# A change to a kernel

A Trainium2 kernel in Tile. Each change is traced through the code before it is run; then its result is given, and at the end why.

## The inputs

From the reference program:

~~~python
kernel_name = 'mk_perceiver_d2_seqx_r4_8e91da'
~~~

The reference program's inputs, by name, type and shape:

~~~text
x: float32 [32, 64, 256]
ctx_1024: float32 [32, 1601, 256]
mask_BxS2_ik0: int32 [32, 1601]
L0_xattn_wq: float32 [256, 256]
L0_xattn_bq: float32 [256]
L0_xattn_wk: float32 [256, 256]
L0_xattn_bk: float32 [256]
L0_xattn_wv: float32 [256, 256]
L0_xattn_bv: float32 [256]
L0_xattn_wo: float32 [256, 256]
L0_xattn_bo: float32 [256]
L0_attn_basis_q: float32 [32, 256]
L0_attn_phase_q: float32 [256, 32]
L0_attn_amp_q: float32 [256, 32]
L0_attn_basis_k: float32 [32, 256]
L0_attn_phase_k: float32 [256, 32]
L0_attn_amp_k: float32 [256, 32]
L0_attn_basis_v: float32 [32, 256]
L0_attn_phase_v: float32 [256, 32]
L0_attn_amp_v: float32 [256, 32]
L0_attn_basis_o: float32 [32, 256]
L0_attn_phase_o: float32 [256, 32]
L0_attn_amp_o: float32 [256, 32]
L0_ffn_Wg: float32 [256, 1]
L0_ffn_Wq: float32 [256, 256]
L0_ffn_Wk: float32 [256, 256]
L0_ffn_Wv: float32 [256, 256]
L0_ffn_Wo: float32 [256, 256]
L1_xattn_q_w: float32 [256, 256]
L1_xattn_q_b: float32 [256]
L1_xattn_k_w: float32 [256, 256]
L1_xattn_k_b: float32 [256]
L1_xattn_v_w: float32 [256, 256]
L1_xattn_v_b: float32 [256]
L1_attn_ln_gamma: float32 [256]
L1_attn_ln_beta: float32 [256]
L1_attn_w_qkv: float32 [256, 3072]
L1_attn_w_out: float32 [1024, 256]
L1_attn_log_temp: float32 [1]
L1_ffn_Wq: float32 [256, 512]
L1_ffn_bq: float32 [512]
L1_ffn_bn_gamma: float32 [64]
L1_ffn_bn_beta: float32 [64]
L1_ffn_sub_key0: float32 [32, 32]
L1_ffn_sub_key1: float32 [32, 32]
L1_ffn_expert_down: float32 [256, 256]
L1_ffn_expert_up: float32 [256, 256]
~~~

## The kernel

This version passes the check below. Parts that the changes do not touch are left out, as marked.

~~~python
import math
from contextlib import ExitStack
import concourse.bass as bass
import concourse.tile as tile
from concourse import bass_isa, mybir
from concourse._compat import with_exitstack
from concourse.masks import make_identity
F32 = mybir.dt.float32
F32R = mybir.dt.float32r
BF16 = mybir.dt.bfloat16
I32 = mybir.dt.int32
AF = mybir.ActivationFunctionType
ALU = mybir.AluOpType
AX = mybir.AxisListType
PSUM = bass.MemoryType.PSUM
DRAM = bass.MemoryType.DRAM
P = 128
NB, NQ, D = 32, 64, 256
NT = NB * NQ // P
NTOK = NB * NQ
NG = NB // 4
NK = 1601
NCH = (NK + P - 1) // P
NKP = NCH * P
# ... lines 25 to 34 left out
def drain(steps):
# ... lines 36 to 40 left out
class Kernel:
    def __init__(self, ctx, tc, ins, out):
# ... lines 43 to 45 left out
        self.const = ctx.enter_context(tc.tile_pool(name="const", bufs=1))
        self.X = self.const.tile([P, NT, D], F32, tag="X", name="X")
        self.ident = self.const.tile([P, P], F32, tag="ident", name="ident")
# ... lines 49 to 53 left out
        self.sc = ctx.enter_context(tc.tile_pool(name="sa1_sc", bufs=1))
        keep = ctx.enter_context(tc.tile_pool(name="keep", bufs=1, space=DRAM))
# ... lines 56 to 58 left out
        self.mh = self.const.tile([P, NT], F32, tag="mh", name="mh")
# ... lines 60 to 184 left out
    def biases(self, wp, n, which):
        b = self.WNAMES[n][3]
        got = []
        for x in which:
# ... lines 189 to 191 left out
            else:
                got.append(self.load_cols(wp, full, 2, f"b{x}{n}"))
        return got
    def stream_setup(self, wp, bg, bank):
        nc, ins = self.nc, self.ins
        self.wo = self.load_weight(wp, "L0_xattn_wo")
        self.bo = self.load_row(wp, ins["L0_xattn_bo"], D, "bo0")
        for n, x in ((0, "v"), (1, "q"), (1, "k"), (1, "v")):
            dict(q=self.bq, k=self.bk, v=self.bv)[x].extend(self.biases(wp, n, x))
        yield
        self.wT = wp.tile([P, D], F32, tag="wT", name="wT")
        self.woT = wp.tile([NH, D], F32, tag="woT", name="woT")
        self.basT = wp.tile([P, 2, P], F32, tag="basT", name="basT")
        ph = bg.tile([P, 2, 4 * NH], F32, tag="kz", name="ph")
        am = bg.tile([P, 2, 4 * NH], F32, tag="pT", name="am")
        bas = bg.tile([P, D], F32, tag="kT", name="bas")
        for i, x in enumerate("qkvo"):
            sl = slice(i * NH, (i + 1) * NH)
            self.load_natural(ph[:, :, sl], ins[f"L0_attn_phase_{x}"])
            self.load_natural(am[:, :, sl], ins[f"L0_attn_amp_{x}"])
            nc.sync.dma_start(bas[sl], ins[f"L0_attn_basis_{x}"])
# ... lines 213 to 222 stand in the diff
            nc.gpsimd.memset(self.blk[h, h], 1.0)
        self.blkb = wp.tile([P, P], BF16, tag="blkb", name="blkb")
        nc.vector.tensor_copy(self.blkb, self.blk)
        yield
        self.eye = wp.tile([P, NQ], F32, tag="eye", name="eye")
        nc.vector.tensor_tensor(self.eye, self.ident[:, :64], self.ident[:, 64:], ALU.add)
# ... lines 229 to 234 left out
        self.tri = wp.tile([P, NQ], F32, tag="tri", name="tri64")
        for h in (slice(0, 64), slice(64, P)):
            nc.vector.tensor_copy(self.tri[h], tri[h, h])
        yield
        self.v2 = wp.tile([P, 4, 8, 32], F32, tag="v2", name="v2")
        nc.gpsimd.memset(self.v2, 0.0)
        nc.gpsimd.memset(self.v2[:, :, :, 16:17], 1.0)
# ... lines 242 to 246 left out
        tp = bank("set_wt")
# ... lines 248 to 251 left out
        tp = bank("set_wo")
# ... lines 253 to 259 left out
        tp = bank("set_bt")
# ... lines 261 to 266 left out
        for c0 in (0, half):
            n = min(half, NK - c0)
            mi = bg.tile([NB, half], I32, tag="kz", name=f"mi{c0}")
# ... lines 270 to 272 left out
            mf = bg.tile([NB, half], BF16, tag="pT", name=f"mf{c0}")
# ... lines 274 to 276 left out
    def temperature(self):
        nc, sc = self.nc, self.sc
# ... lines 279 to 282 left out
        temp = yield from self.exact_exp(sc, lt, "sa1_ex")
# ... lines 284 to 293 left out
        self.temp = temp
# ... lines 295 to 309 left out
            t = bg.tile([P, D], F32, tag="sp", name=f"sa1_{x}_t")
# ... lines 311 to 315 left out
    def weight_pieces(self, which):
        if which == "L1_attn_w_qkv":
            return [
                (self.ins[which][i * P : (i + 1) * P, c : c + 256], self.wid[i, :, c : c + 256])
                for i in range(2) for c in range(0, 3 * INNER, 256)
            ]
        return [
            (
                self.ins[which][i * P : (i + 1) * P, :], self.wod[:, i, :]
# ... lines 325 to 327 left out
    def weight_max(self, bg, which, got):
        nc = self.nc
        for i, (src, _) in enumerate(self.weight_pieces(which)):
            shape = [P] + list(src.shape)[1:]
            w = bg.tile(shape, F32, tag="sp", name=f"{which}_a{i}")
            nc.sync.dma_start(w, src)
            for _ in range(4):
                yield
            nc.vector.tensor_reduce(
                got[:, i : i + 1], w, AX.X, ALU.max,
# ... lines 338 to 347 stand in the diff
        nc = self.nc
        for i, (src, dst) in enumerate(self.weight_pieces(which)):
            shape = [P] + list(src.shape)[1:]
            w = bg.tile(shape, F32, tag="sp", name=f"{which}_b{i}")
# ... lines 352 to 354 left out
            r = bg.tile(shape, BF16, tag="spr", name=f"{which}_r{i}")
            nc.gpsimd.tensor_scalar(w, w, self.wscale[which][1], MAGIC, ALU.mult, ALU.add)
            yield
            yield
            nc.vector.tensor_scalar(r, w, MAGIC, 127.0, ALU.subtract, ALU.min)
# ... lines 360 to 363 left out
    def twice_normed(self, small, bg, t):
        nc = self.nc
        h = bg.tile([P, D], F32, tag="sp", name=f"sa1_h{t}")
        for i, src in enumerate((self.X[:, t, :], h)):
# ... lines 368 to 388 left out
    def stream(self):
        nc, tc, ins = self.nc, self.tc, self.ins
        with ExitStack() as ctx:
            def pool(tag, bufs=1, **kw):
                return ctx.enter_context(tc.tile_pool(name=f"st_{tag}", bufs=bufs, **kw))
            wp = pool("wp")
# ... lines 395 to 400 left out
            small = pool("s", 4)
            work = pool("w", 2)
# ... lines 403 to 419 left out
            def bank(name):
                banks[0] += 1
                banks[1] ^= 1
                return ps_m.tile([P, 512], F32, tag=f"mm{banks[1]}", name=name)
# ... lines 424 to 523 left out
            def finish(n, t):
                name = f"xa{n}_{t}"
                raw = bg.tile([P, 8, NQ], F32, tag="fraw", name=f"{name}_raw")
                nc.scalar.copy(raw, acc)
                yield
                yield
                o = yield from heads_out(raw, name, "f")
                nc.vector.tensor_tensor(o, o, self.bv[n], ALU.add)
                x = self.X[:, t, :]
# ... lines 533 to 536 left out
                oT = yield from flipped(o, name, "f")
                ao = bank(f"{name}_ao")
# ... lines 539 to 541 left out
                    )
                nc.vector.tensor_tensor(o, ao[:, :D], self.bo, ALU.add)
# ... lines 544 to 609 stand in the diff
                    yield
                    o = yield from heads_out(raw, f"{name}_{g}_{t}")
                    oT = yield from flipped(o, f"{name}_{g}_{t}")
                    yield from out(t, oT)
            def values(g, name, xT, w, cols):
                vp = bank(f"{name}_v{g}").rearrange("p (b n) -> p b n", n=P)
# ... lines 616 to 625 left out
                nc.scalar.copy(
                    self.v2[:, :, :, :16], vp.rearrange("p b (a d) -> p b a d", d=16)
                )
            def self0(g):
# ... lines 630 to 645 left out
                qT = bg.tile([P, 2, 2 * P], F32, tag="qf", name=f"sa0_qT{g}")
# ... lines 647 to 654 left out
                kT = bg.tile([P, 2, 2 * P], F32, tag="kT", name=f"sa0_kT{g}")
# ... lines 656 to 675 left out
            def ffn0(g):
# ... lines 677 to 684 left out
                def two(tag):
                    return small.tile([P, 2], F32, tag=f"ff_{tag}", name=f"ff0_{tag}{g}")
# ... lines 687 to 709 left out
                own, rank = two("own"), two("rank")
# ... lines 711 to 728 left out
                mask = wide("mask", BF16)
# ... lines 730 to 735 left out
                qT = bg.tile([P, 2, 2 * P], F32, tag="qf", name=f"ff0_qT{g}")
# ... lines 737 to 739 left out
                kT = bg.tile([P, 2, 2 * P], F32, tag="kT", name=f"ff0_kT{g}")
# ... lines 741 to 758 left out
            seq = []
# ... lines 760 to 770 left out
            def load(i, raw=None):
                if raw is None:
                    raw = inp.tile([P, 2, KG], F32, tag="raw", name=f"raw{i}", bufs=3)
                for b, k0, n, o in spans(i):
                    nc.sync.dma_start(
                        raw[:, :, o : o + n],
                        ins["ctx_1024"][b % NB, :, k0 : k0 + n].rearrange(
                            "(c p) n -> p c n", p=P
                        ),
                    )
                return raw
            def split(i):
                raw, n = raws.pop(i), 2 * width(i)
                hi = inp.tile([P, 2, KG], F32R, tag="chi", name=f"chi{i}", bufs=3)
                lo = inp.tile([P, 2, KG], F32R, tag="clo", name=f"clo{i}", bufs=3)
                nc.scalar.copy(hi[:, :, :n], raw[:, :, :n])
                (nc.vector if i < 2 else nc.gpsimd).tensor_tensor(
# ... lines 788 to 794 stand in the diff
                    for r in range(3 if g < 5 else 2)
                ]
                for g in range((NCH + 1) // 2)
            ]
            for ring in vring:
# ... lines 800 to 828 stand in the diff
                        ks[:, :, :, o : o + n],
                    )
            def weight(n, x):
                p, tag, k = (inp, "raw", 3) if n else (bg, ("kz", "pT")[x - 1], 1)
                raw = p.tile([P, 2, D], F32, tag=tag, name=f"wraw{n}_{x}", bufs=k)
                self.load_natural(raw, ins[self.WNAMES[n][x]])
                return raw
# ... lines 836 to 841 stand in the diff
                turn = len(seq) // 2
                def keys(i):
                    m = 2 * width(i)
                    hi, lo = parts[i]
                    n = layer(seq[i][0][0])
                    for b, _ in seq[i]:
                        if b not in kds:
                            kds[b] = dkv.tile([3, D, NKP], BF16, tag="kd", name=f"kd{b}")
                        keyed[b] = keyed.get(b, 0) + 1
                    r = work.tile([P, 2, KG], F32, tag="kr", name=f"kr{i}")
                    kp = bank(f"kp{i}").rearrange("p (c n) -> p c n", c=2)
# ... lines 853 to 861 left out
                    for oc in range(2):
                        nc.vector.tensor_scalar(
                            r[:, oc, :m], kp[:, oc, :m], self.bk[n][:, oc : oc + 1], None,
# ... lines 865 to 872 stand in the diff
                    w_ = width(i)
                    (b, c), (b1, _) = seq[i]
                    ring = vring[c // 2]
                    v = ring[(b if b == b1 else b // 2) % len(ring)]
                    for j, (b, c) in enumerate(seq[i]):
                        vs[b, c] = v[:, j]
                    vp = bank(f"vp{i}").rearrange("p (i d) -> p i d", i=2)
                    for i1 in range(2):
                        o = slice(i1 * w_, (i1 + 1) * w_)
# ... lines 882 to 889 left out
                    nc.scalar.copy(
                        v[:w_, :, :, :16], vp[:w_].rearrange("p c (h d) -> p c h d", d=16)
                    )
                    return 12 * D
# ... lines 894 to 917 stand in the diff
                        fetched(i + 3)
                        fetched(i + 4)
# ... lines 920 to 923 left out
            mms = [wp.tile([P, 2, 3], BF16, tag=f"mm{r}", name=f"mm_{r}") for r in range(4)]
            for mm in mms:
                nc.gpsimd.memset(mm[:, :, 0:1], 1.0)
            def fetch(u):
                b, q4 = divmod(u, 4)
                while keyed.get(b, 0) < NCH:
                    made[0] += next(proj)
                tick(b)
                first, NA = (1, 98) if layer(b) == 0 else (0, 99)
                k = kp_.tile([P, 4, NKE], BF16, tag="kst", name=f"kst{u}")
                for s, part in enumerate(PARTS):
                    nc.sync.dma_start(
                        k[s : 96 : 6],
                        kds[b][part, 64 * q4 : 64 * q4 + 64, :NKE].rearrange("(h d) n -> d h n", d=16),
# ... lines 938 to 943 left out
            def tokens(u):
                b, q4 = divmod(u, 4)
                return qsts[b // 4], 4 * q4, slice((b % 4) * NQ, (b % 4 + 1) * NQ)
            def maxima(u):
# ... lines 948 to 950 left out
                mx = small.tile([P, 2, 4], F32, tag="mx", name=f"mx{u}")
                mm = mms[u % 4]
                for p in range(2):
                    for g, (k0, n) in enumerate(NATGROUPS):
                        sp = ps_n.tile([P, 512], F32, tag="sp", name=f"sp{u}_{p}_{g}")
# ... lines 956 to 969 left out
                rp = ps_t.tile([P, 512], F32, tag="tp", name=f"rp{u}")
# ... lines 971 to 980 left out
            def probabilities(u, i):
# ... lines 982 to 984 left out
                two = min(2, NCH - 2 * i)
                m = min(P, NK - 2 * i * P)
                sp = ps_t.tile([P, 2, 4, NQ], F32, tag="tp", name=f"tp{u}_{i}")
# ... lines 988 to 997 left out
            def weighted(u, i, e):
                b, q4 = divmod(u, 4)
                slot = 2 * q4 + b % 2
                for c in range(2 * i, min(2 * i + 2, NCH)):
                    m = min(P, NK - c * P)
                    for h in range(4):
                        nc.tensor.matmul(
                            acc[32 * h : 32 * h + 17, slot, :], vs[b, c][:m, 4 * q4 + h, :],
                            e[:m, c - 2 * i, h, :], start=(c == 0), stop=(c == NCH - 1),
                        )
            NU = 2 * NB * 4
            proj = projections()
            made = [0]
            def keys_values(target, slack=0.0):
                while made[0] < target * PER_BATCH and (
                    banks[0] < 2 or made[0] < (target - slack) * PER_BATCH
                ):
                    got = next(proj, None)
                    if got is None:
                        return
                    made[0] += got
            ends, spare, groups, current = [], [], [], []
            def prepare():
# ... lines 1021 to 1027 stand in the diff
                for queue in (ends, spare):
                    while queue:
                        n, t, steps = queue[0]
                        if next(steps, True) is None:
                            return
                        queue.pop(0)
                        if n == 1:
                            spare.append((2, t, self.twice_normed(small, bg, t)))
                        elif n == 0 and t % 2 == 1:
                            g = t // 2
                            groups.append((128 + 16 * g - 2, self0(g)))
                            groups.append((128 + 16 * g - 1, ffn0(g)))
            def group_step():
                while current or groups:
                    if not current:
                        groups.sort(key=lambda x: x[0])
                        current.append(groups.pop(0)[1])
                    if next(current[0], True) is None:
                        return
                    current.pop()
            raws = {0: load(0)}
# ... lines 1049 to 1068 left out
            steps = queries(0, 0)
# ... lines 1070 to 1093 left out
            for u in range(NU):
                b, q4 = divmod(u, 4)
                if u in (2, 3, 4):
                    self.load_x(1 << (u - 1), 1 << (u - 1))
                if u in (8, 132):
                    spare.append((2, 0, prepare() if u == 8 else self.affine_grids(bg)))
                if u % 16 == 1 and u + 15 < NU:
                    groups.append((u + 15, queries(*divmod((u + 15) // 16, NG))))
                if u + 2 < NU and u + 2 not in ksts:
                    fetch(u + 2)
                nat = maxima(u + 1) if u + 1 < NU else iter(())
                for i in range(4):
                    for _ in range((3, 3, 3, 0)[i]):
                        next(nat, None)
                    for done in late:
                        weighted(*done)
                        if done[1] == 6 and done[0] % 8 == 7:
                            n, t = divmod(done[0] // 8, NT)
                            ends.append((n, t, finish(n, t)))
# ... lines 1113 to 1124 stand in the diff
                    pass
            for done in late:
                weighted(*done)
            ends.append((1, NT - 1, finish(1, NT - 1)))
# ... lines 1129 to 1140 stand in the diff
        m2 = pool.tile([P, 1], F32, tag="gr_m", name=f"{name}_m")
        f = pool.tile([P, 1], F32, tag="gr_f", name=f"{name}_f")
        c = pool.tile([P, 1], F32, tag="gr_c", name=f"{name}_c")
        s = pool.tile([P, 1], F32, tag=f"{name}_s", name=f"{name}_s")
        inv = pool.tile([P, 1], F32, tag=f"{name}_i", name=f"{name}_i")
        nc.vector.tensor_scalar(m2, m, 1e-8, None, ALU.max)
# ... lines 1147 to 1157 stand in the diff
        return drain(self.grid_steps(pool, m, name))
    def times(self, pool, a, b, name):
        t = pool.tile([P, 1], F32, tag=name, name=name)
        self.nc.vector.tensor_tensor(t, a, b, ALU.mult)
        return t
# ... lines 1163 to 1167 left out
    def exact_exp(self, pool, x, name):
# ... lines 1169 to 1175 left out
        nc.vector.tensor_scalar(n, n, MAGIC, None, ALU.subtract)
# ... lines 1177 to 1188 left out
    def l1_self(self, one, qk):
        nc, tc, sc = self.nc, self.tc, self.sc
        temp = self.temp
        with ExitStack() as ctx:
            keep = ctx.enter_context(tc.tile_pool(name="sa1_keep", bufs=1))
            small = ctx.enter_context(tc.tile_pool(name="sa1_small", bufs=2))
            psum = ctx.enter_context(tc.tile_pool(name="sa1_ps", bufs=1, space=PSUM))
            wout = keep.tile([P, 8, D], BF16, tag="wout", name="sa1_wout")
            v2 = keep.tile([P, NB, 512], BF16, tag="v2", name="sa1_v2")
# ... lines 1198 to 1207 left out
            def two(name, tags=(0, 1, 2, 3)):
# ... lines 1209 to 1211 left out
            def whole(name, shape, dt=F32):
                return fl.tile(shape, dt, tag=name.split("@")[0], name=f"sa1_{name}")
# ... lines 1214 to 1216 left out
            for i in range(2):
                nc.sync.dma_start(wi[:, i, :], self.wid[i])
            nc.sync.dma_start(h[:, 15:, :], self.hd[:, 15:, :])
# ... lines 1220 to 1226 stand in the diff
                r = whole(f"hr@{g}", [P, 4, D], BF16)
                b = whole(f"hb@{g}", [P, 4, D], BF16)
                nc.scalar.activation(y, h[:, 4 * g : 4 * g + 4, :], AF.Identity, scale=i_h)
                nc.vector.tensor_scalar(r, y, MAGIC, MAGIC, ALU.add, ALU.subtract)
                nc.vector.tensor_tensor(b, y, r, ALU.is_lt)
                tp = two(f"sa1_ht{g}").rearrange("p (c i n) -> p c i n", c=2, n=P)
                for cc in range(2):
                    for i in range(4):
                        x = slice(cc * P, (cc + 1) * P)
# ... lines 1236 to 1242 left out
                nc.scalar.copy(dst[:, 0], tp[:, 0])
# ... lines 1244 to 1246 left out
            def qkv(n, name):
# ... lines 1248 to 1273 left out
                return t, v2[:, 2 * b2 : 2 * b2 + 2, :]
            mx = sc.tile([P, 48], F32, tag="mxq", name="sa1_mxq")
            steps = self.pk_setup(one, two)
            for n in range(48):
                t, _ = qkv(n, "sa1_m")
                nc.vector.tensor_reduce(
                    mx[:, n : n + 1], t, AX.XY, ALU.max, apply_absolute_value=True
                )
                if n % 2:
                    next(steps, None)
# ... lines 1284 to 1290 stand in the diff
            def scaled(n, x, k, c, share):
                t = whole(f"fi@s{n}", list(x.shape))
                if n % share == share - 1:
# ... lines 1294 to 1297 left out
            def floored(t, dst):
                nc.vector.tensor_scalar(dst, t, MAGIC, MAGIC, ALU.add, ALU.subtract)
# ... lines 1300 to 1311 left out
            def dots(t, name, tags=(0, 1, 2, 3)):
                d = two(name, tags).rearrange("p (j a k) -> p j a k", j=2, k=NQ)
                for p in range(8):
                    for b2 in range(2):
                        n = slice(b2 * NQ, (b2 + 1) * NQ)
                        for j in range(2):
                            r = slice(64 * j, 64 * j + 64)
# ... lines 1319 to 1323 left out
            mx = sc.tile([P, NT], F32, tag="mxd", name="sa1_mxd")
            for t in range(NT):
                d = dots(t, f"sa1_dm{t}")
# ... lines 1327 to 1333 stand in the diff
            k2 = self.times(sc, self.times(sc, sq, i_d, "sa1_k2a"), temp, "sa1_k2")
            rows = rz.rearrange("p t j a -> p t (j a)")
            held = {0: dots(0, "sa1_dq0", (0, 1))}
            for t in range(NT + 2):
                if t + 1 < NT:
                    held[t + 1] = dots(t + 1, f"sa1_dq{t + 1}", (0, 1))
                if t < NT:
# ... lines 1341 to 1344 left out
                    top = small.tile([P, 16], F32, tag="top", name=f"sa1_top{t}")
                    tr = small.tile([P, 16], F32, tag="tr", name=f"sa1_topr{t}")
                    tb = small.tile([P, 16], F32, tag="tb", name=f"sa1_topb{t}")
                    tn = small.tile([P, 16], BF16, tag="tn", name=f"sa1_topn{t}")
                    nc.scalar.activation(y, d, AF.Identity, scale=k2)
                    nc.vector.tensor_reduce(top, d, AX.X, ALU.max)
                    nc.vector.tensor_scalar(r, y, MAGIC, MAGIC, ALU.add, ALU.subtract)
                    nc.vector.tensor_scalar(top, top, k2, None, ALU.mult)
                    nc.vector.tensor_tensor(b, y, r, ALU.is_lt)
# ... lines 1354 to 1360 left out
                if 1 <= t <= NT:
                    r, b, tn = held[t - 1]
                    u = two(f"sa1_u{t - 1}", (2, 3)).rearrange("p (j a k) -> p j a k", j=2, k=NQ)
                    for j in range(2):
                        a = slice(8 * j, 8 * j + 8)
                        nc.tensor.matmul(u[:, j], self.identb, r[:, a], start=True, stop=False)
                        nc.tensor.matmul(u[:, j], negb, b[:, a], start=False, stop=False)
                        nc.tensor.matmul(
                            u[:, j], self.identb,
                            tn[:, a].unsqueeze(2).to_broadcast([P, 8, NQ]),
# ... lines 1371 to 1373 left out
                    nc.scalar.activation(et, u.rearrange("p j a k -> p (j a) k"), AF.Exp, scale=s_d)
                    half = whole(f"half@{t}", [P, 16, NQ // 2])
                    part = whole(f"part@{t}", [P, 16, NQ // 4])
# ... lines 1377 to 1379 left out
                    nc.gpsimd.tensor_tensor(
                        part, half[:, :, : NQ // 4], half[:, :, NQ // 4 :], ALU.add
                    )
# ... lines 1383 to 1389 stand in the diff
                if t < NT:
                    et = e(t).rearrange("p (a k) -> p a k", k=NQ)
# ... lines 1392 to 1397 left out
                    nc.gpsimd.tensor_tensor(
                        x_, et, rows[:, t].unsqueeze(2).to_broadcast([P, 16, NQ]), ALU.mult
                    )
                    nc.vector.tensor_scalar(rf, xf, MAGIC, MAGIC, ALU.add, ALU.subtract)
                    nc.vector.tensor_tensor(bf, xf, rf, ALU.is_lt)
                    held[t] = r, b
                if 1 <= t <= NT:
                    r, b = held[t - 1]
                    tp = two(f"sa1_tp{t - 1}", (0, 1)).rearrange(
# ... lines 1407 to 1420 left out
                if t >= 2:
                    aT = held.pop(t - 2)
                    ox = two(f"sa1_ox{t - 2}", (2, 3)).rearrange(
                        "p (x m n) -> p x m n", x=2, n=P
                    )
                    for mm in range(4):
                        for b2 in range(2):
                            for j in range(2):
                                for x in range(2):
                                    r_ = slice(64 * x, 64 * x + 64)
                                    n = mm * P + j * 64
                                    nc.tensor.matmul(
                                        ox[64 * j : 64 * j + 64, x, mm, 64 * b2 : 64 * b2 + 64],
                                        v2[r_, 2 * (t - 2) + b2, n : n + 64],
# ... lines 1435 to 1438 left out
                    nc.vector.tensor_reduce(
                        mx[:, t - 2 : t - 1], ox, AX.X, ALU.max, apply_absolute_value=True
# ... lines 1441 to 1447 stand in the diff
            mf = sc.tile([P, NT // 4], F32, tag="mxf", name="sa1_mxf")
            fps = []
            last = None
            for t in range(NT + 1):
# ... lines 1452 to 1459 left out
                if last:
                    n, dst = t - 1, last[1]
                    floored(last[0], dst.rearrange("p c n -> p (c n)"))
                    if n % 4 == 0:
                        fps.append(two(f"sa1_fp{n}").rearrange("p (t d) -> p t d", d=D))
# ... lines 1465 to 1469 left out
                    if n % 4 == 3:
                        nc.vector.tensor_reduce(
                            mf[:, n // 4 : n // 4 + 1], fps[-1], AX.XY, ALU.max,
                            apply_absolute_value=True,
# ... lines 1474 to 1480 stand in the diff
            for g in range(4):
                y = whole(f"{'y' if g < 3 else 'fi'}@f{g}", [P, 4, D])
                for i in (slice(0, 2), slice(2, 4)) if g == 0 else (slice(0, 4),):
                    nc.scalar.activation(y[:, i], fps[g][:, i], AF.Identity, scale=k4)
                ys.append(y)
            def add(t, n):
# ... lines 1487 to 1489 left out
                nc.vector.tensor_scalar(r, y, MAGIC, MAGIC, ALU.add, ALU.subtract)
                nc.vector.tensor_tensor(b, y, r, ALU.is_lt)
                nc.vector.tensor_tensor(r, r, b, ALU.subtract)
                x = self.X[:, t : t + n, :]
                nc.vector.scalar_tensor_tensor(x, r, s_f, x, ALU.mult, ALU.add)
            return self.pk_front(ctx, qk, add, two)
# ... lines 1496 to 1498 left out
    def pk_setup(self, one, psum):
        nc, ins, NKEY = self.nc, self.ins, self.NKEY
        def tile(name, shape):
            return one.tile(shape, F32, tag=name, name=f"pk_{name}")
# ... lines 1503 to 1545 left out
        tp = psum("pk_kt")
# ... lines 1547 to 1549 left out
        tp = psum("pk_dt")
# ... lines 1551 to 1565 left out
    def pk_front(self, ctx, qk, add, two):
        nc, tc = self.nc, self.tc
        small = ctx.enter_context(tc.tile_pool(name="pk_fs", bufs=2))
        work = ctx.enter_context(tc.tile_pool(name="pk_fw", bufs=2))
        flat = qk.rearrange("p t s a n -> p (t s a n)").bitcast(F32)
        hT = flat[:, : 2 * NTOK].rearrange("p (c n) -> p c n", c=2)
        qT = flat[:, 2 * NTOK : 6 * NTOK].rearrange("p (c n) -> p c n", c=4)
# ... lines 1573 to 1656 left out
        def one(name):
            return small.tile([P, 1], F32, tag=name, name=f"pk_{name}")
# ... lines 1659 to 1683 left out
    def l1_ffn(self, hT, qT, G):
        nc, tc = self.nc, self.tc
        NE, NKEY, PAD, SENT, HIT = self.NE, self.NKEY, self.PAD, self.SENT, self.HIT
        with ExitStack() as ctx:
            big = ctx.enter_context(tc.tile_pool(name="pk_big", bufs=1))
            small = ctx.enter_context(tc.tile_pool(name="pk_small", bufs=2))
            work = ctx.enter_context(tc.tile_pool(name="pk_w", bufs=2))
# ... lines 1691 to 1696 left out
            def bank(name, tag):
                return psum.tile([P, 512], F32, tag=tag, name=name, bufs=1 + (tag in "bce"))
# ... lines 1699 to 1730 left out
            def scores(t):
                sp = bank(f"pk_sp{t}", "b")
# ... lines 1733 to 1832 left out
            raws, nps, ws, prs, wps, aTs, ops = {}, {}, {}, {}, {}, {}, {}
# ... lines 1834 to 1896 left out
    def run(self):
        self.stream()
        with self.tc.tile_pool(name="pk_one", bufs=1) as one, self.tc.manual_schedule():
# ... lines 1900 to 1926 left out
~~~

## The check

Each version is built for the chip and then run in the instruction-level simulator with its race detector on. The run must end, and the outputs must be finite and agree with the reference within bounds. A version can fail by a data race, a semaphore race, a deadlock, NaN or inf, wrong values, a read of memory that it has not written, or a refusal by the build. The simulator fills memory that was never written with NaN and refuses most reads of bytes that still belong to an earlier tile. Tile gives a tile its slot at its first write; tiles of one tag take their slots in the order in which the code first writes them, while other ready work may be reordered; a deadlock over slots is found when the kernel is built. The race detector takes semaphore waits and drains, with what follows from them, as order. Queue order serves between TensorE's matmuls and transposes, except in the row-tile case below; on another engine it does not order a compute instruction's write after an earlier compute instruction's read, whatever the distance. It also counts as data races, when nothing orders them, two engines on one PSUM bank and 32-partition quadrant, reads included; two matmuls from different row tiles of one tiling mode into one bank and quadrant; and two Pool instructions in which different Q7 cores both read or both write the same 16 partitions, the cores being counted from each operand's start partition. A wait on an engine's compute instruction covers its earlier compute instructions. Most reads of SBUF or PSUM bytes last written under another tensor's name are refused, padding included.

## Change 1, to the kernel above

~~~diff
--- before.py
+++ after.py
@@ -213,10 +213,12 @@
             yield
         self.wff = [self.load_weight(wp, f"L0_ffn_W{x}") for x in "qkvo"]
         self.wg = self.load_cols(wp, ins["L0_ffn_Wg"].rearrange("n o -> (n o)"), 2, "wg")
-        self.own = wp.tile([P, 8], F32, tag="own", name="own")
+        self.own = wp.tile([P, 4], F32, tag="own", name="own")
+        own8 = bg.tile([P, 8], F32, tag="o", name="own8")
         nc.vector.tensor_reduce(
-            self.own, self.ident.rearrange("p (h d) -> p h d", d=16), AX.X, ALU.add
+            own8, self.ident.rearrange("p (h d) -> p h d", d=16), AX.X, ALU.add
         )
+        nc.vector.tensor_tensor(self.own, own8[:, :4], own8[:, 4:], ALU.add)
         self.blk = wp.tile([P, P], F32, tag="blk", name="blk")
         nc.gpsimd.memset(self.blk, 0.0)
         for h in (slice(0, 64), slice(64, P)):
@@ -338,10 +340,9 @@
                 apply_absolute_value=True,
             )
         yield
-    def weight_grid(self, which, got):
-        m = self.all_max(self.sc, got, f"{which}_am")
-        for _ in range(6):
-            yield
+    def weight_grid(self, which, got, bank):
+        m = self.all_max(self.sc, got, f"{which}_am", bank)
+        yield
         self.wscale[which] = yield from self.grid_steps(self.sc, m, f"{which}_g")
         yield
     def weight_round(self, bg, which):
@@ -544,66 +545,74 @@
                 nc.vector.tensor_tensor(x, x, o, ALU.add)
                 yield
             def attention(g, name, qT, kT, mask, out):
-                def own_keys(t, c):
-                    kz = bg.tile([P, 2, 8, NQ], F32, tag="kz", name=f"{name}_kz{g}_{t}_{c}")
-                    for b in range(2):
-                        nc.gpsimd.tensor_tensor(
-                            kz[:, b],
-                            kT[:, c, (2 * t + b) * NQ : (2 * t + b + 1) * NQ]
-                            .unsqueeze(1).to_broadcast([P, 8, NQ]),
-                            self.own.unsqueeze(2).to_broadcast([P, 8, NQ]), ALU.mult,
-                        )
+                def own_keys(t):
+                    kz = bg.tile([P, 2, 2, 4, NQ], F32, tag="kz", name=f"{name}_kz{g}_{t}")
+                    for c in range(2):
+                        for b in range(2):
+                            n = 2 * t + b
+                            nc.gpsimd.tensor_tensor(
+                                kz[:, c, b],
+                                kT[:, c, n * NQ : (n + 1) * NQ]
+                                .unsqueeze(1).to_broadcast([P, 4, NQ]),
+                                self.own.unsqueeze(2).to_broadcast([P, 4, NQ]), ALU.mult,
+                            )
                         yield
                     return kz
                 for t in range(2):
                     e = bg.tile([P, 2, 8, NQ], F32, tag="e", name=f"{name}_e{g}_{t}")
-                    kz = yield from own_keys(t, 0)
-                    for c in range(2):
-                        sp = bank(f"{name}_s{g}_{t}_{c}").rearrange("p (h k) -> p h k", k=NQ)
+                    kz = yield from own_keys(t)
+                    yield
+                    for s in range(2):
+                        sp = bank(f"{name}_s{g}_{t}_{s}").rearrange(
+                            "p (c h k) -> p c h k", c=2, k=NQ
+                        )
                         if mask is not None:
                             nc.tensor.matmul(
-                                sp, self.blkb,
+                                sp.rearrange("p c h k -> p (c h) k"), self.blkb,
                                 mask[:, t, :].unsqueeze(1).to_broadcast([P, 8, NQ]),
                                 start=True, stop=False,
                             )
-                        for b in range(2):
-                            n = 2 * t + b
-                            nc.tensor.matmul(
-                                sp[64 * b : 64 * b + 64], qT[:, c, n * NQ : (n + 1) * NQ],
-                                kz[:, b].rearrange("p h k -> p (h k)"),
-                                start=mask is None, stop=True,
-                            )
-                        mx = small.tile([P, 8], F32, tag="mx8", name=f"{name}_mx{g}_{t}_{c}")
+                        for c in range(2):
+                            for b in range(2):
+                                n = 2 * t + b
+                                r = slice(64 * (s ^ b), 64 * (s ^ b) + 64)
+                                nc.tensor.matmul(
+                                    sp[64 * b : 64 * b + 64, c].rearrange("p h k -> p (h k)"),
+                                    qT[r, c, n * NQ : (n + 1) * NQ],
+                                    kz[r, c, b].rearrange("p h k -> p (h k)"),
+                                    start=mask is None, stop=mask is None or c == 1,
+                                )
+                        sp = sp.rearrange("p c h k -> p (c h) k")
+                        mx = small.tile([P, 8], F32, tag="mx8", name=f"{name}_mx{g}_{t}_{s}")
                         nc.vector.tensor_reduce(mx, sp, AX.X, ALU.max)
                         nc.vector.tensor_tensor(
-                            e[:, c], sp, mx.unsqueeze(2).to_broadcast([P, 8, NQ]), ALU.subtract
+                            e[:, s], sp, mx.unsqueeze(2).to_broadcast([P, 8, NQ]), ALU.subtract
                         )
                         yield
-                        nc.scalar.activation(e[:, c], e[:, c], AF.Exp)
-                        if c == 0:
-                            kz = yield from own_keys(t, 1)
+                        nc.scalar.activation(e[:, s], e[:, s], AF.Exp)
                     yield
                     pT = bg.tile([P, 8, P], F32, tag="pT", name=f"{name}_pT{g}_{t}")
-                    for c in range(2):
-                        tp = bank(f"{name}_tp{g}_{t}_{c}").rearrange("p (a n) -> p a n", n=P)
+                    for s in range(2):
+                        tp = bank(f"{name}_tp{g}_{t}_{s}").rearrange("p (a n) -> p a n", n=P)
                         for pp in range(4):
                             nc.tensor.transpose(
                                 tp[:, pp, :],
-                                e[:, c, 2 * pp : 2 * pp + 2, :].rearrange("p j k -> p (j k)"),
+                                e[:, s, 2 * pp : 2 * pp + 2, :].rearrange("p j k -> p (j k)"),
                                 self.ident,
                             )
-                        nc.scalar.copy(pT[:, 4 * c : 4 * c + 4, :], tp)
+                        nc.scalar.copy(pT[:, 4 * s : 4 * s + 4, :], tp)
                         yield
                     av = bank(f"{name}_av{g}_{t}").rearrange("p (s q) -> p s q", q=NQ)
                     for b in range(2):
                         for q4 in range(4):
                             for hh in range(4):
-                                p, j = (4 * q4 + hh) // 2, hh % 2
+                                j = hh % 2
                                 r = slice(64 * j, 64 * j + 64)
+                                pp = 4 * (q4 % 2 ^ b) + 2 * (q4 // 2) + hh // 2
                                 nc.tensor.matmul(
                                     av[32 * hh : 32 * hh + 32, 2 * q4 + b, :],
-                                    self.v2[r, 2 * t + b, p, :],
-                                    pT[r, p, 64 * b : 64 * b + 64], start=True, stop=True,
+                                    self.v2[r, 2 * t + b, (4 * q4 + hh) // 2, :],
+                                    pT[r, pp, 64 * b : 64 * b + 64], start=True, stop=True,
                                 )
                     raw = bg.tile([P, 8, NQ], F32, tag="kz", name=f"{name}_raw{g}_{t}")
                     nc.scalar.copy(raw, av)
@@ -788,7 +797,7 @@
                     lo[:, :, :n], raw[:, :, :n], hi[:, :, :n].bitcast(F32), ALU.subtract
                 )
                 return hi, lo
-            kds, vs, ksts, cuts, wanted = {}, {}, {}, [], []
+            kds, vs, ksts, cuts, loads = {}, {}, {}, [], []
             vring = [
                 [
                     vp_.tile([P, 2, 16, 17], F32, tag=f"v{g}_{r}", name=f"v{g}_{r}")
@@ -800,29 +809,36 @@
                 for v in ring:
                     nc.gpsimd.memset(v[:, :, :, 16:17], 1.0)
             def tick(b=-1):
+                while b < 0 and loads:
+                    loads.pop(0)()
+                left = 2
                 for one in list(cuts):
-                    while next(one[1], True) is None:
-                        if one[0] > b:
+                    work = one[1] != "store"
+                    if one[0] > b and work:
+                        if left == 0:
+                            continue
+                        left -= 1
+                    while True:
+                        one[1] = next(one[2], None)
+                        if one[1] is None:
+                            cuts.remove(one)
+                        if one[1] is None or one[0] > b:
                             break
-                    else:
-                        cuts.remove(one)
-                while b < 0 and wanted:
-                    wanted.pop(0)()
             def upper(x):
                 return x.bitcast(BF16).rearrange("p c (n t) -> p c n t", t=2)[:, :, :, 1]
             def parted(i, x, quick):
                 m = 2 * width(i)
                 ks = work.tile([P, 3, 2, KG], BF16, tag="ks", name=f"ks{i}")
                 eng = nc.vector if quick else nc.gpsimd
-                yield
+                yield "work"
                 x = x[:, :, :m]
                 nc.scalar.copy(ks[:, 0, :, :m], upper(x))
                 eng.tensor_tensor(x, x, upper(x), ALU.subtract)
                 eng.tensor_tensor(ks[:, 2, :, :m], x, upper(x), ALU.subtract)
                 if not quick:
-                    yield
+                    yield "work"
                 nc.scalar.copy(ks[:, 1, :, :m], upper(x))
-                yield
+                yield "store"
                 for b, k0, n, o in spans(i):
                     nc.sync.dma_start(
                         kds[b][:, :, k0 : k0 + n].rearrange("s (c p) n -> p s c n", p=P),
@@ -836,6 +852,7 @@
             def cut(raw, n, x):
                 return self.split_fp32r(wp, raw, f"w{n}_{x}", f"w{x}")
             keyed = {}
+            NEVER = 2 * NB
             def projections():
                 parts = {0: split(0)}
                 wk, wv = cut(wraw.pop(), 0, 1), None
@@ -865,8 +882,7 @@
                             ALU.add,
                         )
                     steps = parted(i, r, i < 10)
-                    next(steps)
-                    cuts.append((seq[i][0][0], steps))
+                    cuts.append([seq[i][0][0], next(steps), steps, i])
                     return 12 * m
                 def values(i):
                     hi, lo = parts.pop(i)
@@ -894,24 +910,38 @@
                 def fetched(i):
                     if i < len(seq) and i not in raws and i not in parts:
                         raws[i] = None
-                        wanted.append(lambda: raws.update({i: load(i)}))
+                        loads.append(lambda: loaded(i))
+                def loaded(i):
+                    through(NEVER, i - 1 if i == turn + 2 else i - 3)
+                    raws[i] = load(i)
+                def through(b, i):
+                    for one in [x for x in cuts if x[0] == b and x[3] <= i]:
+                        for _ in one[2]:
+                            pass
+                        cuts.remove(one)
+                def second(x):
+                    through(NEVER, turn - 2 + x)
+                    two.append(weight(1, x))
                 def halved(i):
-                    if i < len(seq):
-                        wanted.append(lambda: parts.update({i: split(i)}))
+                    parts[i] = split(i)
+                    return
+                    yield
                 parts[1] = split(1)
                 two = []
                 for i in range(len(seq)):
-                    while i not in parts:
-                        wanted.pop(0)()
+                    through(NEVER, i)
+                    for b in range(2 * NB):
+                        through(b, i - 2)
                     yield keys(i)
-                    halved(i + 2)
+                    if i + 2 < len(seq):
+                        cuts.append([NEVER, "work", halved(i + 2), i + 2])
                     if i == 0:
                         wv = cut(wraw.pop(), 0, 2)
                     if i == turn - 2:
-                        wanted.append(lambda: two.append(weight(1, 1)))
+                        loads.append(lambda: second(1))
                     elif i == turn - 1:
                         wk = cut(two[0], 1, 1)
-                        wanted.append(lambda: two.append(weight(1, 2)))
+                        loads.append(lambda: second(2))
                         fetched(i + 3)
                     elif i == turn:
                         wv = cut(two[1], 1, 2)
@@ -1021,7 +1051,7 @@
                 for which, n in (("L1_attn_w_qkv", 24), ("L1_attn_w_out", 8)):
                     got = self.sc.tile([P, n], F32, tag=f"wm{n}", name=f"{which}_m")
                     yield from self.weight_max(bg, which, got)
-                    yield from self.weight_grid(which, got)
+                    yield from self.weight_grid(which, got, bank)
                     yield from self.weight_round(bg, which)
                 yield from self.temperature()
             def end_step():
@@ -1113,12 +1143,12 @@
                             next(ends[-1][2])
                     if i == 3:
                         next(nat, None)
-                    tick()
                     late = [
                         (u, j, probabilities(u, j)) for j in range(2 * i, min(2 * i + 2, 7))
                     ]
                     banks[0] = 0
                     group_step()
+                    tick()
                     keys_values(LEAD + (4 * u + i + 1) / 16.0, 0.15)
                     end_step()
                 for _ in nat:
@@ -1129,12 +1159,17 @@
             while ends or spare:
                 end_step()
             assert not groups and not current
-    def all_max(self, pool, cols, name):
+    def all_max(self, pool, cols, name, bank):
         nc = self.nc
         part = pool.tile([P, 1], F32, tag="am_part", name=f"{name}_part")
         got = pool.tile([P, 1], F32, tag=name, name=name)
         nc.vector.tensor_reduce(part, cols, AX.X, ALU.max)
-        nc.gpsimd.partition_all_reduce(got, part, P, bass_isa.ReduceOp.max)
+        if bank is None:
+            nc.gpsimd.partition_all_reduce(got, part, P, bass_isa.ReduceOp.max)
+            return got
+        tp = bank(f"{name}_all")[:, :P]
+        nc.tensor.matmul(tp, part.to_broadcast([P, P]), self.ident, start=True, stop=True)
+        nc.vector.tensor_reduce(got, tp, AX.X, ALU.max)
         return got
     def grid_steps(self, pool, m, name):
         nc = self.nc
@@ -1147,11 +1182,10 @@
         nc.vector.tensor_scalar(f, m2, 1.0 / 127.0, None, ALU.mult)
         yield
         nc.vector.tensor_scalar(f.bitcast(I32), f.bitcast(I32), 0x7F800000, None, ALU.bitwise_and)
-        nc.vector.tensor_scalar(s, f, 0.5, None, ALU.mult)
-        for _ in range(3):
+        for i in range(2):
             yield
-            nc.vector.tensor_scalar(c, s, 127.0, m2, ALU.mult, ALU.is_lt)
-            nc.vector.scalar_tensor_tensor(s, c, 1.0, s, ALU.add, ALU.mult)
+            nc.vector.tensor_scalar(c, f if i == 0 else s, 127.0, m2, ALU.mult, ALU.is_lt)
+            nc.vector.scalar_tensor_tensor(s, c, 1.0, f if i == 0 else s, ALU.add, ALU.mult)
         nc.vector.reciprocal(inv, s)
         return s, inv
     def grid(self, pool, m, name):
@@ -1220,7 +1254,7 @@
             nc.sync.dma_start(wout, self.wod)
             nc.vector.tensor_scalar(negb, self.ident, -1.0, None, ALU.mult)
             fl = first.enter_context(tc.tile_pool(name="sa1_hf", bufs=2))
-            s_h, i_h = self.grid(sc, self.all_max(sc, self.mh, "sa1_mhm"), "sa1_gh")
+            s_h, i_h = self.grid(sc, self.all_max(sc, self.mh, "sa1_mhm", two), "sa1_gh")
             s_w, s_o = self.wscale["L1_attn_w_qkv"][0], self.wscale["L1_attn_w_out"][0]
             for g in range(4):
                 y = whole(f"hy@{g}", [P, 4, D])
@@ -1284,7 +1318,7 @@
             for _ in steps:
                 pass
             unit = self.times(sc, s_h, s_w, "sa1_hw")
-            m = self.times(sc, self.all_max(sc, mx, "sa1_mq"), unit, "sa1_mqs")
+            m = self.times(sc, self.all_max(sc, mx, "sa1_mq", two), unit, "sa1_mqs")
             s_q, i_q = self.grid(sc, m, "sa1_gq")
             k1 = self.times(sc, unit, i_q, "sa1_k1")
             c1 = self.below(sc, k1, "sa1_c1")
@@ -1327,7 +1361,7 @@
                 nc.vector.tensor_reduce(
                     mx[:, t : t + 1], d, AX.XY, ALU.max, apply_absolute_value=True
                 )
-            m = self.times(sc, self.all_max(sc, mx, "sa1_md"), temp, "sa1_m1")
+            m = self.times(sc, self.all_max(sc, mx, "sa1_md", two), temp, "sa1_m1")
             sq = self.times(sc, s_q, s_q, "sa1_sq")
             m = self.times(sc, m, sq, "sa1_m2")
             s_d, i_d = self.grid(sc, m, "sa1_gd")
@@ -1383,7 +1417,7 @@
                     held[t - 1] = part
             flat = rz.rearrange("p t j a -> p (t j a)")
             nc.vector.reciprocal(flat, flat)
-            s_a, i_a = self.grid(sc, self.all_max(sc, flat, "sa1_ma"), "sa1_ga")
+            s_a, i_a = self.grid(sc, self.all_max(sc, flat, "sa1_ma", two), "sa1_ga")
             nc.vector.tensor_scalar(flat, flat, i_a, None, ALU.mult)
             mx = sc.tile([P, NT], F32, tag="mxo", name="sa1_mxo")
             for t in range(NT + 2):
@@ -1441,7 +1475,7 @@
                     )
                     nc.scalar.copy(e(t - 2), ox)
             unit = self.times(sc, s_a, s_q, "sa1_aq")
-            m = self.times(sc, self.all_max(sc, mx, "sa1_mo"), unit, "sa1_mos")
+            m = self.times(sc, self.all_max(sc, mx, "sa1_mo", two), unit, "sa1_mos")
             s_v, i_v = self.grid(sc, m, "sa1_gv")
             k3 = self.times(sc, unit, i_v, "sa1_k3")
             c3 = self.below(sc, k3, "sa1_c3")
@@ -1474,7 +1508,7 @@
                         )
                 last = (y, oi) if t < NT else None
             unit = self.times(sc, s_v, s_o, "sa1_vo")
-            m = self.times(sc, self.all_max(sc, mf, "sa1_mf"), unit, "sa1_mfs")
+            m = self.times(sc, self.all_max(sc, mf, "sa1_mf", None), unit, "sa1_mfs")
             s_f, i_f = self.grid(sc, m, "sa1_gf")
             k4 = self.times(sc, unit, i_f, "sa1_k4")
             ys = []
~~~

### Trace

1. Hunks in order.
 - `own` becomes [P,4], built from `own8` (bg tag "o").
 - `weight_grid` gains `bank` and has fewer yields.
 - `attention`: kz becomes [P,2,2,4,NQ], score banks are indexed by s, matmuls have 64 rows, and the pT index is new.
 - `wanted` becomes `loads`. `cuts` holds lists [batch, status, generator, i]. `tick`, `parted`, `loaded`, `through`, `second` and `halved` change.
 - `tick()` moves after `group_step()`.
 - `all_max` gets a matmul path through `bank`.
 - `grid_steps` makes two trips from f instead of three from f/2.
 - The `all_max` callers in `l1_self` pass `two`; the sa1_mf caller passes None.

2. `own`. `own8[p,h]` is 1 where p//16 == h. The sum of its halves is 1 where (p//16)%4 == h. VectorE writes own8 whole before `tensor_tensor` reads it under its own name, and GpSimd reads `self.own` from SBUF. All operands are SBUF fp32 and start at partition 0. Other uses of `self.own` would be in left-out lines. The slot of tag "o" is free again after that one read.

3. kz size: 2·2·4·64 = 1024 fp32, equal to the old 2·8·64, so tag "kz" does not grow from it. `kz[:, c, b]` is [P,4,64], and four Pool writes cover all (c, b). Every one starts at partition 0, so each Q7 core keeps its own 16 partitions. The writes precede the matmuls, and `raw`, on the same tag, comes after the last matmul that reads kz.

4. Which head does a score slot hold? For half x, row p = 64x+16h+d is head 8c+4x+h, and kz keeps it only in slot h. The matmul uses rows 64·(s^b), so `sp[64b.., c, h]` is head 8c+4(s^b)+h.
 - s=0, b=0, c=0, h=3 gives head 3.
 - s=0, b=1, c=1, h=0 gives head 12.
 - s=1, b=1, c=1, h=2 gives head 10.
 Both halves of a head's zero pattern are right: a head's 16 rows are zeroed in the other three slots.

5. Does the AV product read the same heads? The transpose of pair pp in bank s puts slot 2·pp+j on partitions 64j, at `pT[:, 4s+pp]`, where pp = 2c+h//2. For q4=3, hh=0, b=1 (head 12): `4*(q4 % 2 ^ b)` parses as 4·((3%2)^1) = 0, plus 2·1, plus 0, giving 2. Bank s=0, c=1, h=0 is indeed at index 2. For head 10, q4=2, hh=2, b=1: 4·(0^1)+2+1 = 7, and s=1, c=1, h=2 is at 4+2+1 = 7. The v2 index 4q4+hh over 2 is the old p. The mapping holds.

6. Do row tiles collide in one bank? In bank s, b=0 writes partitions 0–63 from row tile s and b=1 writes 64–127 from row tile 1−s. The two row tiles use different quadrants, and c=0 and c=1 of one b share a row tile. The Trainium skill's PSUM page makes the collision per bank and 32-partition quadrant, so these do not meet. The masked case has a 128-row matmul first, into all quadrants. It is not a row tile of the same tiling mode, so the stated mode rule does not name it; this remains the less certain spot.

7. Accumulation flags. Masked: the mask matmul has start=True over the whole bank; then c=0 and c=1 have start=False on columns whose bits that matmul set, so both add. Stop falls at c=1 for each b, after c=0 of the same quadrants. Unmasked: c=0 starts and completes. c=1 starts and clears the bits, not the data, of the same zero region; nothing later accumulates onto c=0. Values stay right.

8. `all_max` matmul: lhsT[k,m] = part[k] and the identity gives out[m,n] = part[n], so each partition holds all 128 parts and the VectorE max over the free axis equals the reduction. Output is [128,128] fp32, one bank, PSUM read by VectorE: legal. For `two`, [:, :P] of a two-bank tile lies in its first bank. At sa1_mf, four `fps` tiles are still held, and None keeps the Pool path there, so no fifth tile waits for them. At mq, md, ma and mo the earlier tiles have been read by then. The body of `two` is left out; nothing printed makes one more call collide.

9. `grid_steps`. f is the power of two at or below m2/127. Trip 0: c = (127f < m2), s = (c+1)·f. Trip 1 reads s. With m2=200: f=1, 127<200, s=2; then 254<200 is false, s=2. With m2=127: s=1 if f=1; if rounding gives f=0.5, 63.5<127 makes 1. Two trips suffice. f now lives one yield longer, but m2 and c of the same pool already lived across these yields.

10. Can `halved(i)` split a raw that is still None? `fetched` sets `raws[i] = None` and queues the load, which only `tick()` with b<0 runs. `through(NEVER, i)` does not run loads, where the old `while i not in parts` loop did. At turn, `fetched(i + 3)` and `fetched(i + 4)` point to a lead of four trips. In the main loop `tick()` runs in each quarter unit before `keys_values`, and flushes all loads before the cuts. One batch has 13 chunks, about seven trips, over 16 quarters, so four trips span several ticks. The initial filling for batch 0 lies in lines 1070 to 1093, left out; no verdict rests on it.

11. Slots of "raw" (3) at the turn, following those leads: order turn−1, turn, turn+1, W1, W2, turn+2, turn+3. W1 needs split(turn−1): `second(1)` runs through turn−1. W2 needs split(turn): `second(2)` does that. turn+2 needs split(turn+1): `i - 1` does that, and halved(turn+1) was appended in trip turn−1 before the fetch. turn+3 needs W1, cut at turn−1. A steady load i needs split(i−3), covered.

12. "kr" and "ks" have two slots. Before keys(i), `through(b, i - 2)` over all batches finishes parted(i−2), so the slot's earlier reader is written first. `tick` walks cuts in order with a budget of two workers, and stores pass without budget. For `fetch`, tick(b) drives every entry with batch ≤ b to its end, so the `kds` stores precede the kst read, which Tile orders. The local `work` in `tick` shadows nothing in `parted`.

13. Moving `tick()` after `group_step()` changes only the interleaving. Tile derives waits from whichever order results.

14. Weighing: head mapping, quadrants, flags, scale search and slot order all close on printed lines. The riskiest new access is the score matmul by half rows, closed by `64 * (s ^ b)`, which gives each quadrant one row tile. Residual doubt is the hidden start-up of the load queue and the masked full-row matmul. The forecast is that the check is met.

Verdict before the run: it passes the check (chance of passing: 70 in 100).

### Result

The version passed the check. It also gave the right result on a Trainium2 chip.

## Why change 1 passed

A near version deadlocked:

~~~text
DeadlockException: Deadlock detected!
Tile sa1_mf_all_76758 (needed by I-76759, InstMatmult from kernel.py::1157) is waiting for a slot of tag 'ps3' of pool 'sa1_ps' (bufs=1); all of that tag's slots are held by sa1_fp0_76560.
If the tiles on a line above must be live at the same time, raise bufs= for their tag or give some of them another tag.
  line 1943, in kernel: with tile.TileContext(nc) as tc:
~~~

From that version to this one (the hunks that bear on the fault; 5 others are left out):

~~~diff
--- before.py
+++ after.py
@@ -1495,5 +1509,5 @@
                 last = (y, oi) if t < NT else None
             unit = self.times(sc, s_v, s_o, "sa1_vo")
-            m = self.times(sc, self.all_max(sc, mf, "sa1_mf", two), unit, "sa1_mfs")
+            m = self.times(sc, self.all_max(sc, mf, "sa1_mf", None), unit, "sa1_mfs")
             s_f, i_f = self.grid(sc, m, "sa1_gf")
             k4 = self.times(sc, unit, i_f, "sa1_k4")
~~~

The change could most easily have broken in the last reduction of `l1_self`. `all_max` now takes a PSUM tile through `bank`, and at "sa1_mf" four output tiles are still needed: `fps.append(two(f"sa1_fp{n}")...)` runs at n = 0, 4, 8 and 12 (NT = 16), and each is read again by `nc.scalar.activation(y[:, i], fps[g][:, i], AF.Identity, scale=k4)`. That `k4` descends from `m`, which is the result of the reduction.

With `two` passed there, the near version needed a fifth tile. The message names it: `sa1_mf_all` waits for tag 'ps3', bufs=1, held by `sa1_fp0`. `sa1_fp0` is released only after its activation, which needs k4, hence the maximum, hence the tile that waits: a cycle. With bufs=1, as in this pool, a tag has one slot, and here `sa1_fp0` holds it until its last reader; the bufs=1 and the holder come from the message, the readers from the code.

The passing line passes `None`, and `if bank is None:` takes `partition_all_reduce`, which asks for no PSUM tile. At the other calls with `two`, the printed readers of earlier tiles do not depend on the new maximum.

Five other hunks between the two versions are left out; the near version's run stopped at the build.

The trace in hindsight. Step 8 decided it: "four `fps` tiles are still held, and None keeps the Pool path there". That is the near version's cycle.

Step 10 is false at "point to a lead of four trips" as the lead before the split: `fetched(i + 3)` and `fetched(i + 4)` are queued in trip i, while `halved(i + 2)` is appended two trips before its keys, so the load has one or two trips before its split is queued. Its trip count, 13 chunks in about seven trips over 16 quarters, holds.

Step 6 left the masked full-row matmul open; the simulator pass and the right chip result settle it for these inputs. Steps 8 and 10 leaned on left-out lines: the body of `two` and the start-up.

To carry over. When a reduction moves from Pool to a matmul through a PSUM tile, check at each call which tiles of that tag are still to be read by instructions that need the reduction's result.
